# A change to a kernel

A Trainium2 kernel in Tile. Each change is traced through the code before it is run; then its result is given, and at the end why.

## The inputs

From the reference program:

~~~python
kernel_name = 'mk_seq_preln_d2_jaxref_r8_7569d6'
~~~

The reference program's inputs, by name, type and shape:

~~~text
L0_attn_x: float32 [4, 512, 256]
L0_attn_slope_rate: float32 [16, 1, 1]
L0_attn_W_qkvu: float32 [1024, 256]
L0_attn_W_out: float32 [256, 256]
L0_ffn_SU_ug: float32 [256]
L0_ffn_SU_dp: float32 [1024]
L0_ffn_Wscale_ug: float32 [2048]
L0_ffn_Wscale_dp: float32 [256]
L0_ffn_W_up: float32 [1024, 256]
L0_ffn_W_gate: float32 [1024, 256]
L0_ffn_W_down: float32 [256, 1024]
L1_attn_Wq: float32 [256, 256]
L1_attn_Wk: float32 [64, 256]
L1_attn_Wv: float32 [64, 256]
L1_attn_Wo: float32 [256, 256]
L1_ffn_ln_w: float32 [256]
L1_ffn_ff_ln_w: float32 [256]
L1_ffn_wq: float32 [256, 2048]
L1_ffn_wk: float32 [256, 512]
L1_ffn_wv: float32 [256, 512]
L1_ffn_wo: float32 [2048, 256]
L1_ffn_wg: float32 [256, 16]
L1_ffn_w1: float32 [16, 256, 256]
L1_ffn_w3: float32 [16, 256, 256]
L1_ffn_w2: float32 [16, 256, 256]
~~~

## The kernel

This version passes the check below. Parts that the changes do not touch are left out, as marked.

~~~python
from contextlib import ExitStack
import numpy as np
import concourse.bass as bass
import concourse.tile as tile
from concourse import mybir
from concourse._compat import with_exitstack
from concourse.masks import make_identity
F32 = mybir.dt.float32
I32 = mybir.dt.int32
AF = mybir.ActivationFunctionType
ALU = mybir.AluOpType
AX = mybir.AxisListType
P = 128
B = 4
S = 512
D = 256
NT = S // P
# ... lines 18 to 21 left out
TOP_K = 4
NEXP = 16
CAP = B * S
NSLOT = B * S * TOP_K // P + NEXP - 1
NFIRST = ((B - 1) * S * TOP_K - NEXP * (P - 1) + P - 1) // P
ROW = 288
# ... lines 28 to 94 left out
):
# ... lines 96 to 102 left out
    def open_psum(stack, name):
        pool_of["ps"] = stack.enter_context(
            tc.tile_pool(name=name, bufs=2, space=bass.MemoryType.PSUM)
# ... lines 106 to 144 left out
    def transposed_pair(dst, col, srcs, scale=None):
        pt = psum1("pt").rearrange("p (c n) -> p c n", c=KC)
        for i, src in enumerate(srcs):
            for c in range(KC):
                nc.tensor.transpose(
                    pt[:, c, i * P : (i + 1) * P], src[:, c * P : (c + 1) * P], ident
                )
        if scale is None:
# ... lines 153 to 178 left out
    def layernorm(b, pool, tag, bufs):
# ... lines 180 to 185 left out
        tiles = []
        for t in range(NT):
# ... lines 188 to 192 left out
            tiles.append(xn)
        return tiles
    def layernorm_T(b):
        tiles = layernorm(b, common, "xn", 6)
# ... lines 197 to 207 left out
    def project_tok(dst, srcT, tok, w, cols, chunks=None):
        chunks = list(range(w.shape[1])) if chunks is None else chunks
# ... lines 210 to 216 left out
    with ExitStack() as l0:
        wp = l0.enter_context(tc.tile_pool(name="w_l0", bufs=1))
        cst0 = wp.tile([P, C_L0], F32, tag="cst0", name="cst0")
        c_l0.append(cst0)
# ... lines 221 to 247 left out
        with ExitStack() as a0:
# ... lines 249 to 251 left out
            ps0 = a0.enter_context(
                tc.tile_pool(name="ps_a0", bufs=1, space=bass.MemoryType.PSUM)
# ... lines 254 to 266 left out
            xns, xnTs, kss, q2s, qds, vzs, uTs, ouTs, ssqs, invs, sms, pos, kds, sqs = (
                {} for _ in range(14)
# ... lines 269 to 285 left out
            def normal_T(b, half):
# ... lines 287 to 289 left out
                for i in range(2):
                    xn = xns.pop(b * NT + 2 * half + i)
# ... lines 292 to 329 left out
            def token_values(b, half):
# ... lines 331 to 335 left out
                for i in range(2):
# ... lines 337 to 339 left out
                    src = pv[:, i, :].rearrange("p (r e d) -> p r e d", e=2, d=16)
                    dst = vz.rearrange("p (r e) d -> p r e d", e=2)
                    for eo in range(2):
                        nc.scalar.copy(
                            dst[:, :, eo, 16 * eo : 16 * eo + 16], src[:, :, eo, :]
# ... lines 345 to 357 left out
            def scores(b, t):
# ... lines 359 to 361 left out
                for m in range(2):
                    for r in range(4):
                        rows = slice(32 * r, 32 * r + 32)
                        nc.tensor.matmul(
                            ss[r][:, m], lhsT=kss[b][rows, m, tok(t)],
                            rhs=q2s[b][rows, m, :, tok(t)], start=True, stop=True,
# ... lines 368 to 386 left out
            def next_state(b, t):
                pkv = bank("pkv")
                flat = vzs[b, t].rearrange("p h d -> p (h d)")
                for m in range(2):
                    vs = flat[:, m * 256 : (m + 1) * 256].rearrange(
                        "p (r x d) -> p r x d", x=4, d=16
                    )[:, :, 0:4:3, :]
                    nc.tensor.matmul(
# ... lines 395 to 397 left out
                        lhsT=kds[b, t][:, m * P : (m + 1) * P], rhs=vs,
# ... lines 399 to 412 left out
            def weigh0(b, t):
                po = ps0.tile([P, 512], F32, tag="po", name="po0")
                pos = po[:, :D].rearrange("p (m q) -> p m q", m=2)
                sm = sms.pop((b, t))
# ... lines 417 to 443 left out
            def square_sum(b, t):
                pq = bank("pssq")
                nc.tensor.matmul(
                    pq[:, 0:1], lhsT=sqs.pop((b, t)), rhs=ones0, start=True, stop=True
# ... lines 448 to 501 left out
            for n in range(B * NT):
# ... lines 503 to 507 left out
                elif b + 1 < B:
# ... lines 509 to 531 left out
        with ExitStack() as f0:
# ... lines 533 to 549 left out
            src, dst = wtmp, wdn
            for h in (1, 2, 4):
                sv, dv = (
                    w.rearrange("p (n two h) d -> p n two h d", two=2, h=h)
                    for w in (src, dst)
# ... lines 555 to 560 left out
                src, dst = dst, src
            wde = wp.tile([P, 8, D], F32, tag="wde", name="wde")
            for a in range(0, 8, 2):
                ph = psum1("phd").rearrange("p (i d) -> p i d", i=2)
                nc.tensor.matmul(
                    ph, lhsT=C("hpos"), rhs=src[:, a : a + 2, :], start=True, stop=True
# ... lines 567 to 604 left out
    wp4 = w4.enter_context(tc.tile_pool(name="w_a2", bufs=1))
# ... lines 606 to 618 left out
        wqs[i] = wp4.tile([P, KC, 2 * P], F32, tag="wq4", bufs=3, name="wq4")
# ... lines 620 to 624 left out
    dram = ctx.enter_context(
        tc.tile_pool(name="dram", bufs=1, space=bass.MemoryType.DRAM)
    )
    xs = dram.tile([NEXP * CAP, ROW], F32, tag="xs", name="xs")
    accs = [
        dram.tile([B * S + P, D], F32, tag=f"acc{i}", name=f"acc{i}") for i in range(2)
    ]
    lists = [dram.tile([P, 5], F32, tag=f"list{i}", name=f"list{i}") for i in range(2)]
# ... lines 633 to 637 left out
    zero = wp3.tile([P, ROW], F32, tag="zero", name="zero")
    nc.gpsimd.memset(zero, 0.0)
    def clear(rows):
        n, width = rows.shape
        nc.sync.dma_start(
            out=rows.rearrange("(n p) d -> p n d", p=P),
# ... lines 644 to 652 left out
    def rows(g):
        return slice(32 * g, 32 * g + 32)
    banks.close()
    with ExitStack() as a1:
# ... lines 657 to 660 left out
        psa = a1.enter_context(
            tc.tile_pool(name="ps_a1", bufs=7, space=bass.MemoryType.PSUM)
# ... lines 663 to 666 left out
        for i in range(2):
            v1 = ap1.tile([P, NT, 4, 32], F32, tag=f"v1_{i}", bufs=1, name=f"v1_{i}")
            nc.gpsimd.memset(v1, 1.0)
            v1s.append(v1)
        to_sums = [i + 16 if i < 16 else i for i in range(32)]
        xnTs, qp1, kr1, mT1, ao1, pv1 = ({} for _ in range(6))
        def rows_of(b):
            tiles = []
            for t in range(NT):
# ... lines 676 to 681 left out
                tiles.append(xn)
            xnTs[b] = ap1.tile([P, KC, S], F32, tag="xnT1", name="xnT1")
            return tiles
        def turn1(b, half, srcs):
            pt = unit1("pt1").rearrange("p (c n) -> p c n", c=KC)
            for i, src in enumerate(srcs):
                for c in range(KC):
                    nc.tensor.transpose(
                        pt[:, c, i * P : (i + 1) * P], src[:, c * P : (c + 1) * P], ident
# ... lines 691 to 699 left out
        def queries1(b, pair, i):
# ... lines 701 to 703 left out
            else:
                q = ap1.tile([P, S], F32, tag="qp", bufs=4, name="qp")
                nc.gpsimd.tensor_tensor(q, qparts.pop((b, pair)), part, ALU.add)
                qp1[b, pair] = q
        def keys1(b, i):
# ... lines 709 to 713 left out
            nc.gpsimd.tensor_tensor(kr1[b], kparts.pop(b), part, ALU.add)
# ... lines 715 to 740 left out
        def row_fill1(b, j, t):
            top = tops[NT * (b % 2) + t]
            for g in range(4):
                sc = unit1("sc")
                nc.tensor.matmul(
                    sc, lhsT=qp1[b, j // 2][rows(g), tok(t)],
                    rhs=kz1[b, j % 2][rows(g), :],
# ... lines 748 to 760 left out
        def col_fill1(b, j, c):
            us = [unit1("sT") for _ in range(4)]
            qr, km = qr1[b, j]
            for g in range(4):
                nc.tensor.matmul(
                    us[g], lhsT=km[rows(g), tok(c)], rhs=qr[rows(g), :],
# ... lines 767 to 772 left out
        def weigh1(b, j, c, pT):
            if c == 0:
                pv1[b, j] = psa.tile([P, 512], F32, tag="oT", bufs=1, name="oT")
            for g in range(4):
                nc.tensor.matmul(
                    pv1[b, j][rows(g), :], lhsT=v1s[b % 2][:, c, g, :],
                    rhs=pT[:, g, :], start=(c == 0), stop=(c == NT - 1),
                )
        def sums1(b, j):
# ... lines 782 to 784 left out
            nc.scalar.copy(raw, pv1.pop((b, j)))
# ... lines 786 to 815 left out
        def extra1():
            if fill1:
                fill1.pop(0)()
# ... lines 819 to 821 left out
        for k in range(-4 * NT, 4 * NT * B + 2):
# ... lines 823 to 826 left out
            if i == 3 and b + 1 < B:
                fill1.append(lambda b=b: values1(b + 1))
# ... lines 829 to 841 left out
            if held is not None:
# ... lines 843 to 848 left out
            if last is not None:
# ... lines 850 to 852 left out
            last = at + (pT,) if pT is not None else None
# ... lines 854 to 865 left out
    with ExitStack() as a2:
        a2.enter_context(tc.manual_schedule())
        rp = m1.enter_context(tc.tile_pool(name="route", bufs=1, side="right"))
        ap2 = a2.enter_context(tc.tile_pool(name="a2", bufs=2))
        units = []
        psu = a2.enter_context(
            tc.tile_pool(name="ps_a2", bufs=4, space=bass.MemoryType.PSUM)
        )
        units.append((psu, 4))
# ... lines 875 to 877 left out
        NU = 4 * B
        hTs, zs, krs, vsrs, qrs, lots, pend = ({} for _ in range(7))
        scores, probs, turned, heaps, wides, rsb, oTs, vds = ({} for _ in range(8))
        held = []
        putting_off = [False]
        def drain(fn):
            if putting_off[0]:
                held.append(fn)
            else:
                fn()
        def drain_one():
            if held:
                held.pop(0)()
        def norm_rows(b):
            hTs[b] = ap2.tile([P, KC, S], F32, tag="hT", bufs=2, name="hT")
            hn = []
            for t in range(NT):
                i = b * NT + t
                h = rp.tile([P, D], F32, tag="hn", bufs=4, name="hn")
# ... lines 897 to 900 left out
                hn.append(h)
            return hn
        def normed(b):
            zs[b] = rp.tile([P, NT, D], F32, tag="z", bufs=2, name="z")
# ... lines 905 to 910 left out
        def turn(dst, col, srcs, scale):
            pt = unit("pt").rearrange("p (c n) -> p c n", c=KC)
            for i, src in enumerate(srcs):
                for c in range(KC):
                    nc.tensor.transpose(
                        pt[:, c, i * P : (i + 1) * P], src[:, c * P : (c + 1) * P], ident
# ... lines 917 to 924 left out
        def rope_half(dst, half, w, at, hT, scale):
            pr = unit("pr")
            project(pr, w, slice(at, at + P), hT, slice(0, S))
            def leave():
                raw = ap2.tile([P, S], F32, tag="raw4", bufs=2, name="raw4")
# ... lines 930 to 936 left out
                ):
                    part = ap2.tile([P, S], F32, tag="part4", bufs=1, name="part4")
                    nc.gpsimd.tensor_tensor(part, raw, R(name), ALU.mult)
                    nc.gpsimd.tensor_tensor(dst[:, i, :], dst[:, i, :], part, op)
            drain(leave)
        def fetch_q(k):
            if k < 2 * NU:
                wqs[k] = wp4.tile([P, KC, 2 * P], F32, tag="wq4", bufs=3, name="wq4")
                nc.sync.dma_start(out=wqs[k], in_=w_q4[k % 8])
        def q_lo(k):
            if k >= 2 * NU:
                return
            qrs[k] = ap2.tile([P, 2, S], F32, tag="qr4", bufs=4, name="qr4")
            rope_half(qrs[k], 0, wqs[k], 0, hTs[k // 8], 1.0)
        def q_hi(k):
            if k >= 2 * NU:
                return
            rope_half(qrs[k], 1, wqs.pop(k), P, hTs[k // 8], 1.0)
            fetch_q(k + 3)
        def keys_lo(q):
            pend[q] = ap2.tile([P, 2, S], F32, tag="krq", bufs=1, name="krq")
            rope_half(pend[q], 0, wk4, 256 * (q % 2), hTs[q // 2], -0.125)
        def keys_hi(q):
            rope_half(pend[q], 1, wk4, 256 * (q % 2) + P, hTs[q // 2], -0.125)
        def twice(u):
            kr = ap2.tile([P, 2, S], F32, tag="kr4", bufs=2, name="kr4")
            part = slice(64 * (u % 2), 64 * (u % 2) + 64)
            for i in range(2):
                nc.sync.dma_start(
                    out=kr[64 * i : 64 * i + 64, :, :], in_=pend[u // 2][part, :, :]
                )
            krs[u] = kr
        def values(q, half):
            if half == 0:
                pend["v"] = ap2.tile([P, NT, 256], F32, tag="vs4", bufs=1, name="vs4")
            pv = unit("pv4").rearrange("p (t n) -> p t n", t=2)
            for i in range(2):
                project_tok(
                    pv[:, i, :], hTs[q // 2], tok(2 * half + i), wv4,
                    slice(256 * (q % 2), 256 * (q % 2) + 256),
                )
            vs = pend["v"]
# ... lines 979 to 998 stand in the diff
            ((0, 0, 0), (2, 0, P)),
            ((0, 1, 0), (2, 1, P)),
            ((1, 0, 0), (1, 1, 2 * P)),
        )
        PARTS = {"3": ((3, 0),), "02": ((0, 0), (2, P)), "1": ((1, 0),)}
        PHASE_OF = ("3", "3", "02", "02", "1")
        def fill(n):
            u, f = divmod(n, 5)
            if f == 0:
                for name in ("mx", "sm", "rs"):
                    lots[u, name] = ap2.tile([P, NT, 8], F32, tag=name, bufs=2, name=name)
            scs = [psu.tile([P, 512], F32, tag="sc", bufs=4, name="sc4") for _ in range(4)]
            for t, jj, at in FILLS[f]:
                w = (t + 1) * P
                for ab in range(2):
                    for s in range(4):
                        nc.tensor.matmul(
                            scs[s][:, at : at + w],
                            lhsT=qrs[2 * u + jj][rows(s), ab, tok(t)],
                            rhs=krs[u][rows(s), ab, :w],
                            start=(ab == 0), stop=(ab == 1),
                        )
            scores[n] = scs
        def least(n):
            u, f = divmod(n, 5)
            mx = lots[u, "mx"]
            probs[n] = []
            for s, sc in enumerate(scores.pop(n)):
                masked = ap2.tile([P, S], F32, tag=f"masked{s}", bufs=1, name="masked")
                for t, jj, at in FILLS[f]:
                    part = slice(at, at + (t + 1) * P)
                    i = 4 * jj + s
                    nc.vector.tensor_tensor_reduce(
                        masked[:, part], sc[:, part],
                        C("cmask")[:, S - (t + 1) * P :], 1.0, 3e38, ALU.add, ALU.min,
                        mx[:, t, i : i + 1],
                    )
                probs[n].append(masked)
# ... lines 1037 to 1045 left out
        def turn_blocks(n):
            u, f = divmod(n, 5)
            phase = PHASE_OF[f]
            if (u, phase) not in turned:
                turned[u, phase] = [
                    ap2.tile([P, 4, S], F32, tag=f"pT{g}", bufs=2, name="pT4")
                    for g in range(2)
                ]
            for s, p in enumerate(probs.pop(n)):
# ... lines 1055 to 1063 left out
        def weigh(u, phase, lo, hi):
            if lo == 0:
                heaps[u, phase] = [
                    unit("po4") for _ in range(4)
                ]
            for c in range(lo, hi):
                for a in range(4):
                    on = [
                        i for i, (t, _) in enumerate(PARTS[phase]) if 4 * t + a >= c
                    ]
                    if not on:
                        continue
                    first, last = on[0], on[-1] + 1
                    for g in range(2):
                        src = turned[u, phase][g][rows(a), :, :]
                        if len(on) == 2:
                            src = src.rearrange("p j (x n) -> p x j n", n=P)
                            src = src[:, 0:2, :, 32 * c : 32 * c + 32]
                        else:
                            at = PARTS[phase][first][1] + 32 * c
                            src = src[:, :, at : at + 32]
                        nc.tensor.matmul(
# ... lines 1086 to 1088 left out
                            lhsT=vsrs[u][rows(a), c, 64 * g : 64 * g + 64],
                            rhs=src, start=(c == 0), stop=(4 * PARTS[phase][first][0] + a == c),
                            skip_group_check=True,
                        )
        def invert(n):
            u, f = divmod(n, 5)
            if f in (1, 3, 4):
                for t, _ in PARTS[PHASE_OF[f]]:
                    nc.vector.reciprocal(lots[u, "rs"][:, t, :], lots[u, "sm"][:, t, :])
        def widen(u, t):
            wides[u, t] = ap2.tile([P, 8, 64], F32, tag="wide", bufs=2, name="wide")
# ... lines 1100 to 1102 left out
        def inverses(u, t):
            pq = unit("pq4")
            wide = wides.pop((u, t)).rearrange("p (j g) n -> p j (g n)", g=2)
            for j in range(4):
                nc.tensor.transpose(pq[:, tok(j)], wide[:, j, :], ident)
            rsb[u, t] = ap2.tile([P, S], F32, tag="rsb", bufs=2, name="rsb")
            to = rsb[u, t]
            drain(lambda: nc.scalar.copy(to, pq))
        def weighed(u, phase):
            heap = heaps.pop((u, phase))
            del turned[u, phase]
            for i, (t, _) in enumerate(PARTS[phase]):
                inv = rsb.pop((u, t)).rearrange("p (j n) -> p j n", j=4)
                oTs[u, t] = ap2.tile([P, 4, P], F32, tag="oT4", bufs=3, name="oT4")
                for a in range(4):
                    nc.vector.tensor_tensor(
                        oTs[u, t][:, :, 32 * a : 32 * a + 32],
                        heap[a][:, i * P : (i + 1) * P].rearrange("p (j n) -> p j n", j=4),
                        inv[:, :, 32 * a : 32 * a + 32], ALU.mult,
                    )
        def out_proj(u, t):
            py = unit("py4")
            oT = oTs.pop((u, t))
# ... lines 1126 to 1130 left out
            z = zs[u // 4][:, t, :]
            def leave():
                y = ap2.tile([P, D], F32, tag="y4", bufs=2, name="y4")
                nc.scalar.copy(y, py[:, :D])
                nc.gpsimd.tensor_tensor(z, z, y, ALU.add)
            drain(leave)
        def route(b):
            z = zs[b]
            st = {}
            def squares():
                ssq = stat.tile([P, NT], F32, tag="ssq", name="ssq")
                for t in range(NT):
                    junk = rp.tile([P, D], F32, tag="hn", bufs=4, name="junk")
                    nc.scalar.activation(
                        junk, z[:, t, :], AF.Square, accum_out=ssq[:, t : t + 1]
                    )
                st["ssq"] = ssq
            def root():
                st["v"] = stat.tile([P, NT], F32, tag="rt_v", name="rt_v")
                nc.gpsimd.tensor_scalar(
                    st["v"], st["ssq"], 1.0 / D, EPS_RMS, ALU.mult, ALU.add
                )
                st["y"] = stat.tile([P, NT], F32, tag="rt_y", name="rt_y")
                nc.scalar.activation(st["y"], st["v"], AF.Ln)
                nc.scalar.activation(st["y"], st["y"], AF.Exp, scale=-0.5)
            def scale():
                y, r = st["y"], stat.tile([P, NT], F32, tag="rt_r", name="rt_r")
                nc.gpsimd.tensor_tensor(r, y, y, ALU.mult)
                nc.gpsimd.tensor_tensor(r, r, st["v"], ALU.mult)
                nc.gpsimd.tensor_scalar(r, r, -0.5, 1.5, ALU.mult, ALU.add)
                nc.gpsimd.tensor_tensor(r, r, y, ALU.mult)
                st["inv"] = r
                st["hn"] = []
                for t in range(NT):
                    h = rp.tile([P, D], F32, tag="hn", bufs=4, name="hn")
                    nc.gpsimd.tensor_scalar(
                        h, z[:, t, :], st["inv"][:, t : t + 1], None, ALU.mult
                    )
                    st["hn"].append(h)
            def rows_out():
                st["hx"] = []
                for t in range(NT):
                    hx = rp.tile([P, ROW], F32, tag="hx", bufs=4, name="hx")
                    nc.gpsimd.tensor_tensor(
                        hx[:, :D], st["hn"][t], SM("ff_ln_row"), ALU.mult
                    )
                    nc.gpsimd.memset(hx[:, D + NEXP :], 0.0)
                    i = b * NT + t
                    nc.gpsimd.tensor_copy(
                        hx[:, D + NEXP : D + NEXP + 1].bitcast(I32), idt[:, i : i + 1]
                    )
                    st["hx"].append(hx)
            def turn_half(half):
                if half == 0:
                    st["h2"] = rp.tile([P, KC, S], F32, tag="h2", bufs=1, name="h2")
                turn(
                    st["h2"], 2 * half * P, st["hn"][2 * half : 2 * half + 2],
                    SM("ff_ln_w"),
                )
            def logits():
                pl = unit("pl").rearrange("p (t n) -> p t n", t=NT)
                for t in range(NT):
                    project_tok(pl[:, t, :NEXP], st["h2"], tok(t), wg, slice(0, NEXP))
                st["lg"] = rp.tile([P, NT, NEXP], F32, tag="lg", bufs=1, name="lg")
                drain(lambda: nc.scalar.copy(st["lg"], pl[:, :, :NEXP]))
                st["rank"] = rp.tile([P, NT, NEXP], F32, tag="rank", bufs=1, name="rank")
            def residual():
                for t in range(NT):
                    xi = xt[b * NT + t]
                    nc.gpsimd.tensor_tensor(xi, xi, z[:, t, :], ALU.add)
            def ranks(half):
                ts = slice(2 * half, 2 * half + 2)
                shape = [P, 2, NEXP, NEXP]
                lg = st["lg"][:, ts, :]
                mine = lg.unsqueeze(3).to_broadcast(shape)
                other = lg.unsqueeze(2).to_broadcast(shape)
                both = rp.tile([P, 2, S], F32, tag="h2", bufs=1, name="both")
                above, same = (
                    both[:, i, :].rearrange("p (t e f) -> p t e f", e=NEXP, f=NEXP)
                    for i in range(2)
                )
                nc.vector.tensor_tensor(above, other, mine, ALU.is_gt)
                nc.vector.tensor_tensor(same, other, mine, ALU.is_equal)
                sv = same.rearrange("p t e f -> p t (e f)")
# ... lines 1215 to 1223 left out
            def gates():
                lg = st["lg"]
                sel = rp.tile([P, NT, NEXP], F32, tag="selx", bufs=1, name="selx")
                nc.vector.tensor_scalar(sel, st["rank"], float(TOP_K), None, ALU.is_lt)
                mx = stat.tile([P, NT], F32, tag="mx", name="mx")
                nc.vector.tensor_reduce(mx, lg, AX.X, ALU.max)
                ex = rp.tile([P, NT, NEXP], F32, tag="ex", bufs=1, name="ex")
                nc.vector.tensor_tensor(
                    ex, lg, mx.unsqueeze(2).to_broadcast([P, NT, NEXP]), ALU.subtract
                )
                nc.scalar.activation(ex, ex, AF.Exp)
                st["ex"], st["sel"] = ex, sel
            def shares():
                ex, sel = st["ex"], st["sel"]
                nc.vector.tensor_tensor(ex, ex, sel, ALU.mult)
                den = stat.tile([P, NT], F32, tag="den", name="den")
                nc.vector.tensor_reduce(den, ex, AX.X, ALU.add)
                rden = stat.tile([P, NT], F32, tag="rden", name="rden")
                nc.vector.reciprocal(rden, den)
                for t in range(NT):
                    nc.gpsimd.tensor_scalar(
                        st["hx"][t][:, D : D + NEXP], ex[:, t, :], rden[:, t : t + 1],
                        None, ALU.mult,
                    )
            def places():
                sel = st["sel"]
                pc = unit("pc").rearrange("p (t n) -> p t n", n=NEXP)
                for t in range(NT):
                    for u in range(t + 1):
                        nc.tensor.matmul(
                            pc[:, t, :], lhsT=C("tri") if u == t else ones,
                            rhs=sel[:, u, :], start=(u == 0), stop=(u == t),
                        )
                for u in range(NT):
                    nc.tensor.matmul(
                        pc[:, NT, :], lhsT=ones, rhs=sel[:, u, :],
                        start=(u == 0), stop=(u == NT - 1),
                    )
                pos = rp.tile([P, NT, NEXP], F32, tag="pos", bufs=1, name="pos")
                nc.vector.tensor_tensor(
                    pos, pc[:, :NT, :], run.unsqueeze(1).to_broadcast([P, NT, NEXP]),
                    ALU.add,
                )
                nc.vector.tensor_tensor(run, pc[:, NT, :], run, ALU.add)
                st["pos"] = pos
            def choose():
                eq = rp.tile([P, TOP_K, NT, NEXP], F32, tag="eq", bufs=1, name="eq")
                for k in range(TOP_K):
                    nc.vector.tensor_scalar(
                        eq[:, k], st["rank"], float(k), None, ALU.is_equal
                    )
                nc.vector.tensor_tensor(
                    eq, eq, st["pos"].unsqueeze(1).to_broadcast([P, TOP_K, NT, NEXP]),
                    ALU.mult,
                )
                at = rp.tile([P, TOP_K, NT], F32, tag="at", bufs=1, name="at")
                nc.vector.tensor_reduce(at, eq, AX.X, ALU.add)
                st["at"] = rp.tile([P, TOP_K, NT], I32, tag="ati", bufs=2, name="ati")
                nc.vector.tensor_copy(st["at"], at)
            def scatter(t, k):
                ins = nc.gpsimd.indirect_dma_start(
                    out=xs[:, :],
                    out_offset=bass.IndirectOffsetOnAxis(
                        ap=st["at"][:, k, t : t + 1], axis=0
                    ),
                    in_=st["hx"][t][:, :],
                    in_offset=None,
                )
                tc.declare_no_dep(ins.ins, group="scatter", reason="rows of their own")
                tc.declare_no_dep(ins.ins, group="last", reason="rows of their own")
                tc.declare_no_dep(ins.ins, group="reads", reason="rows of full tiles")
                tc.add_to_no_dep_group("last" if b == B - 1 else "scatter", ins.ins)
                scattered[b == B - 1].append(ins.ins.name)
                nc.gpsimd.memset(gap, 0.0)
            def turned_both():
                turn_half(1)
                routed.append(b)
            pause = (False, lambda: None)
            return [
                (False, squares), (False, root), (False, scale), (False, rows_out),
                (False, residual), (True, lambda: turn_half(0)), (True, turned_both),
                (True, logits), (False, lambda: ranks(0)), pause, (False, lambda: count(0)),
# ... lines 1306 to 1313 stand in the diff
        valid = wp1.tile([P, NSLOT], I32, tag="valid", name="valid")
        wats = wp1.tile([P, NSLOT], I32, tag="wats", name="wats")
        wrows = wp1.tile([P, NEXP], I32, tag="wrows", name="wrows")
        place = wp1.tile([P, NEXP], F32, tag="place", name="place")
        goes = wp1.tile([P, NSLOT], I32, tag="goes", name="goes")
        taken = wp1.tile([P, NEXP], F32, tag="taken", name="taken")
        nc.gpsimd.iota(goes, [[0, NSLOT]], base=B * S, channel_multiplier=1)
        nc.vector.memset(taken, 0.0)
        def plan_tiles(phase):
            lo, hi = PHASES[phase]
            pos = C("iota")
            def small(name, n=NEXP):
                return rp.tile([P, n], F32, tag=name, name=name)
            cnt, tiles, first = small("cnt"), small("tiles"), small("first")
            nc.vector.tensor_scalar(cnt, C("e16"), -float(CAP), 1.0, ALU.mult, ALU.add)
            nc.vector.tensor_tensor(cnt, cnt, run, ALU.add)
            cube = rp.tile([P, NEXP, NEXP], F32, tag="cube", name="cube")
            wide = [P, NEXP, NEXP]
            some = cnt
            if phase == 0:
                some = small("some")
                nc.vector.tensor_scalar(some, cnt, 0.5 - P, None, ALU.add)
            nc.vector.tensor_tensor(
                cube, some.unsqueeze(2).to_broadcast(wide),
                C("m128").unsqueeze(1).to_broadcast(wide), ALU.is_gt,
            )
            nc.vector.tensor_reduce(tiles, cube, AX.X, ALU.add)
            nc.vector.tensor_tensor(tiles, tiles, taken, ALU.subtract)
            nc.vector.tensor_tensor(
                cube, C("before").rearrange("p (e f) -> p e f", f=NEXP),
                tiles.unsqueeze(1).to_broadcast(wide), ALU.mult,
            )
            nc.vector.tensor_reduce(first, cube, AX.X, ALU.add)
            mine, past = small("mine"), small("past")
            nc.vector.tensor_scalar(mine, first, pos, None, ALU.is_le)
            nc.vector.tensor_tensor(past, first, tiles, ALU.add)
            nc.vector.tensor_scalar(past, past, pos, None, ALU.is_gt)
            nc.vector.tensor_tensor(mine, mine, past, ALU.mult)
            if phase == 0:
# ... lines 1353 to 1360 left out
                nc.vector.tensor_tensor(
                    cube, C("before").rearrange("p (e f) -> p e f", f=NEXP),
                    used.unsqueeze(1).to_broadcast(wide), ALU.mult,
                )
                nc.vector.tensor_reduce(ahead, cube, AX.X, ALU.add)
# ... lines 1366 to 1369 left out
                nc.vector.tensor_tensor(place, place, ahead, ALU.add)
            info = rp.tile([P, 5, NEXP], F32, tag="info", name="info")
            off = small("off")
            if phase == 0:
                nc.vector.tensor_scalar(off, first, -1.0, None, ALU.mult)
            else:
                nc.vector.tensor_tensor(off, taken, first, ALU.subtract)
            nc.vector.tensor_scalar(off, off, float(P), None, ALU.mult)
            nc.vector.tensor_copy(info[:, 0, :], C("e16"))
            nc.vector.tensor_scalar(info[:, 1, :], C("e16"), float(CAP), None, ALU.mult)
            nc.vector.tensor_tensor(info[:, 1, :], info[:, 1, :], off, ALU.add)
            nc.vector.tensor_tensor(info[:, 2, :], cnt, off, ALU.subtract)
            nc.vector.tensor_scalar(info[:, 3, :], place, float(WIDE), None, ALU.mult)
            nc.vector.tensor_tensor(
                info[:, :4, :], info[:, :4, :],
                mine.unsqueeze(1).to_broadcast([P, 4, NEXP]), ALU.mult,
            )
            nc.vector.scalar_tensor_tensor(
                info[:, 4, :], place, pos, C("e16"), ALU.is_equal, ALU.mult
            )
            tab = small("tab", 5)
            nc.vector.memset(tab, 0.0)
            nc.vector.tensor_reduce(tab[:, :5], info, AX.X, ALU.add)
            at128 = small("at128", 1)
            nc.vector.tensor_scalar(at128, pos, float(P), None, ALU.mult)
            nc.vector.tensor_tensor(tab[:, 1:2], tab[:, 1:2], at128, ALU.add)
            nc.vector.tensor_tensor(tab[:, 2:3], tab[:, 2:3], at128, ALU.subtract)
            nc.sync.dma_start(out=lists[phase], in_=tab)
            nc.sync.dma_start(
                out=tall[:, lo:hi, :],
                in_=lists[phase][: hi - lo, :].unsqueeze(0).to_broadcast([P, hi - lo, 5]),
            )
            nc.vector.tensor_copy(starts[:, lo:hi], tall[:, lo:hi, 1])
            nc.vector.tensor_scalar(
                valid[:, lo:hi], tall[:, lo:hi, 2], C("iota"), None, ALU.is_gt
            )
            nc.vector.tensor_copy(wats[:, lo:hi], tall[:, lo:hi, 3])
            if phase == 0:
                nc.vector.tensor_scalar(
# ... lines 1409 to 1419 stand in the diff
                        piece()
                        break
                else:
                    return
        def fresh(b):
            hn = []
            return [
                (False, lambda: hn.extend(norm_rows(b))),
                (False, lambda: normed(b)),
                (True, lambda: turn(hTs[b], 0, hn[:2], SM("ln_w"))),
                (True, lambda: turn(hTs[b], 2 * P, hn[2:], SM("ln_w"))),
            ]
        start = fresh(0)
        for i in (0, 2, 3):
            start[i][1]()
        keys_lo(0)
        keys_hi(0)
        twice(0)
        q_lo(0)
        q_hi(0)
        twice(1)
        q_lo(1)
# ... lines 1442 to 1448 stand in the diff
            u, f = divmod(n, 5)
            v = u - 1
            on = u < NU
            q = u // 2 + 1
            putting_off[0] = on
            if made < B and u >= 4 * made - 2 and (made < 2 or made - 2 in routed):
                soon.extend(fresh(made))
                made += 1
            if u % 2 == 1 and q < 2 * B and f == 0:
                soon.append((True, lambda q=q: keys_lo(q)))
                soon.append((True, lambda q=q: keys_hi(q)))
                soon.append((False, lambda q=q: twice(2 * q)))
                soon.append((True, lambda q=q: values(q, 0)))
                soon.append((True, lambda q=q: values(q, 1)))
            if u % 4 == 0 and f == 4 and 0 < u < 4 * B:
                later.extend(route(u // 4 - 1))
                if u // 4 == B - 1:
# ... lines 1466 to 1474 stand in the diff
                widen(u, 3)
            if f == 0 and v >= 0:
                widen(v, 0)
                widen(v, 2)
            if f == 1 and v >= 0:
# ... lines 1480 to 1491 stand in the diff
                    inverses(v, 2)
                if f == 1:
                    out_proj(v, 3)
                    inverses(v, 1)
                if f == 2:
                    out_proj(v, 0)
                    out_proj(v, 2)
                if f == 3:
                    out_proj(v, 1)
            if on:
                if f == 1:
                    q_lo(2 * u + 2)
                if f == 2:
                    q_hi(2 * u + 2)
                if f == 3:
                    q_lo(2 * u + 3)
                    q_hi(2 * u + 3)
# ... lines 1509 to 1522 stand in the diff
                weigh(v, "1", 0, 8)
# ... lines 1524 to 1531 stand in the diff
        a2.close()
        w4.close()
        m1.enter_context(tc.manual_schedule())
        ep = m1.enter_context(tc.tile_pool(name="m1", bufs=2))
        pse = m1.enter_context(
            tc.tile_pool(name="ps_m1", bufs=1, space=bass.MemoryType.PSUM)
        )
        units.append((pse, 2))
        xin, hTs_, aTs, pas, gates_, w_at = ({} for _ in range(6))
        wp = w4.enter_context(tc.tile_pool(name="w_exp", bufs=1))
        wall = wp.tile([P, NEXP * WIDE], F32, tag="wall", name="wall")
        def fetch_weights(k):
            row = nc.values_load(
                wrows[0:1, k : k + 1], engines=[mybir.EngineType.SP],
                skip_runtime_bounds_check_because="an expert's number times 128",
            )
            ins = nc.sync.dma_start(
                out=wall[:, k * WIDE : (k + 1) * WIDE], in_=w_exp[bass.ds(row, P), :]
            )
            tc.declare_no_dep(ins.ins, group="uses", reason="of places read before")
        def matmul_expert(i, out, lhsT, at, n, **kw):
            ins = nc.tensor.matmul(
                out, lhsT=lhsT, rhs=wall[:, bass.ds(w_at[i] + at, n)], **kw
            )
            if i < NEXP:
                tc.add_to_no_dep_group("uses", ins.ins)
        def fetch_rows(i):
            x_at = nc.values_load(
                starts[0:1, i : i + 1], engines=[mybir.EngineType.SP],
                skip_runtime_bounds_check_because="a tile's start lies among the rows",
            )
            xin[i] = ep.tile([P, ROW], F32, tag="xin", bufs=4, name="xin")
            ins = nc.sync.dma_start(out=xin[i], in_=xs[bass.ds(x_at, P), :])
            if i < NFIRST:
                tc.declare_no_dep(ins.ins, group="last", reason="rows of full tiles")
                tc.add_to_no_dep_group("reads", ins.ins)
            for name in scattered[i >= NFIRST] if i in (0, NFIRST) else ():
                tc.add_manual_dep(
# ... lines 1570 to 1573 left out
                    reason="rows that the reads may take",
# ... lines 1575 to 1608 left out
            nc.vector.tensor_tensor(a, ph[:, D:], g, ALU.mult)
            pas[i] = a
        def turn_hidden(i):
            pt = pse.tile([P, 512], F32, tag="pa", name="pa")
            pt = pt[:, : 2 * P].rearrange("p (c n) -> p c n", c=2)
            for c in range(2):
                nc.tensor.transpose(pt[:, c, :], pas[i][:, c * P : (c + 1) * P], ident)
            aTs[i] = ep.tile([P, 2, P], F32, tag="aTx", name="aTx")
            nc.scalar.copy(aTs[i], pt)
        def give(i):
            py = pse.tile([P, 512], F32, tag="pyx", name="pyx")[:, :D]
            for c in range(2):
                matmul_expert(
                    i, py, aTs[i][:, c, :], (4 + c) * D, D,
                    start=(c == 0), stop=(c == 1),
                )
            y = ep.tile([P, D], F32, tag="yx", bufs=4, name="yx")
            nc.scalar.activation(y, py, AF.Copy, scale=gates_[i])
            nc.gpsimd.indirect_dma_start(
                out=accs[i % 2][:, :],
                out_offset=bass.IndirectOffsetOnAxis(ap=goes[:, i : i + 1], axis=0),
                in_=y[:, :],
                in_offset=None,
                compute_op=ALU.add,
            )
        fetch_weights(0)
        for i in range(3):
            fetch_rows(i)
        for n in range(-2, NSLOT + 1):
            if 0 <= n + 1 < NSLOT:
                hidden(n + 1)
                if n + 2 < NEXP:
                    fetch_weights(n + 2)
            if 0 <= n + 2 < NSLOT:
                address(n + 2)
                turn_in(n + 2)
            if 0 <= n < NSLOT:
                turn_hidden(n)
            if 0 <= n - 1 < NSLOT:
# ... lines 1648 to 1655 stand in the diff
        for b in range(B):
            for i, acc in enumerate(accs):
                sums[b, i] = sp.tile([P, NT, D], F32, tag=f"sum{b}{i}", name="sum")
                nc.sync.dma_start(
                    out=sums[b, i],
                    in_=acc[b * S : (b + 1) * S, :].rearrange("(t p) d -> p t d", p=P),
                )
        for b in range(B):
            nc.vector.tensor_tensor(sums[b, 0], sums[b, 0], sums[b, 1], ALU.add)
            for t in range(NT):
                nc.vector.tensor_tensor(
                    sums[b, 0][:, t, :], sums[b, 0][:, t, :], xt[b * NT + t], ALU.add
                )
            nc.sync.dma_start(
                out=out[b].rearrange("(t p) d -> p t d", p=P), in_=sums[b, 0]
            )
def _constants():
    f = np.float32
    p = np.arange(P)
    q = np.arange(P)[None, :]
    cst = np.zeros((P, C_N), f)
    cst[:, C_COLS["idx"]] = np.maximum(q - p[:, None], 0)
    cst[:, C_COLS["tri"]] = q >= p[:, None]
    cst[:, C_COLS["arr"]] = q + 1
    cst[:, C_COLS["bd"]] = (q // 16) == (p[:, None] // 16)
    cst[:, C_COLS["cmask"]][:, 384:] = np.where(q > p[:, None], f(1e30), f(0))
    cst[:, C_COLS["minus"]] = np.where(
        p[:, None] % 32 == [16, 1, 18, 3], f(-1), f(0)
    )
    cst[:, C_COLS["eo"]] = (p[:, None] // 16) % 2 == np.arange(2)[None, :]
    cst[:, C_COLS["karr"]] = P - (p[:, None] + 1)
    e = np.arange(NEXP)
    cst[:, C_COLS["iota"]] = p[:, None]
    cst[:, C_COLS["e16"]] = e
    cst[:, C_COLS["m128"]] = P * e
    cst[:, C_COLS["before"]] = (e[None, :] < e[:, None]).reshape(1, -1)
    had = np.ones((1, 1), f)
    while had.shape[0] < P:
        had = np.block([[had, had], [had, -had]])
# ... lines 1695 to 1812 left out
def kernel(**inputs):
# ... lines 1814 to 1817 left out
    for name, a in _arrays(inputs).items():
        a = np.ascontiguousarray(a)
        arrays[f"in_{name}_dram"] = a
        args.append(
            nc.dram_tensor(
# ... lines 1823 to 1825 left out
    args.append(nc.dram_tensor("out_0_dram", (B, S, D), F32, kind="ExternalOutput").ap())
# ... lines 1827 to 1830 left out
~~~

## The check

Each version is built for the chip and then run in the instruction-level simulator with its race detector on. The run must end, and the outputs must be finite and agree with the reference within bounds. A version can fail by a data race, a semaphore race, a deadlock, NaN or inf, wrong values, a read of memory that it has not written, or a refusal by the build. The simulator fills memory that was never written with NaN and refuses most reads of bytes that still belong to an earlier tile. Tile gives a tile its slot at its first write; tiles of one tag take their slots in the order in which the code first writes them, while other ready work may be reordered; a deadlock over slots is found when the kernel is built. The race detector takes semaphore waits and drains, with what follows from them, as order. Queue order serves between TensorE's matmuls and transposes, except in the row-tile case below; on another engine it does not order a compute instruction's write after an earlier compute instruction's read, whatever the distance. It also counts as data races, when nothing orders them, two engines on one PSUM bank and 32-partition quadrant, reads included; two matmuls from different row tiles of one tiling mode into one bank and quadrant; and two Pool instructions in which different Q7 cores both read or both write the same 16 partitions, the cores being counted from each operand's start partition. A wait on an engine's compute instruction covers its earlier compute instructions. Most reads of SBUF or PSUM bytes last written under another tensor's name are refused, padding included.

## Change 1, to the kernel above

~~~diff
--- before.py
+++ after.py
@@ -979,20 +979,19 @@
             def leave():
                 nc.scalar.copy(vs[:, 2 * half : 2 * half + 2, :], pv)
                 if half == 1:
-                    vd = dram.tile([S, 256], F32, tag="vd", bufs=2, name="vd")
-                    nc.sync.dma_start(
-                        out=vd.rearrange("(t p) d -> p t d", p=P), in_=vs
-                    )
+                    vd = dram.tile([2, 32, 16, P], F32, tag="vd", bufs=2, name="vd")
+                    for p2 in range(2):
+                        for cc in range(4):
+                            nc.sync.dma_start(
+                                out=vd[p2, :, cc:16:4, :],
+                                in_=vs[rows(cc), :, P * p2 : P * p2 + P],
+                            )
                     vds[q] = vd
             drain(leave)
-        def spread(u):
-            vsr = ap2.tile([P, 16, P], F32, tag="vsr", bufs=2, name="vsr")
-            src = vds[u // 2][:, P * (u % 2) : P * (u % 2) + P]
-            for a in range(4):
-                nc.sync.dma_start(
-                    out=vsr[rows(a), :, :], in_=src.rearrange("(c i) d -> i c d", i=32)
-                )
-            vsrs[u] = vsr
+        def spread(u, a):
+            if a == 0:
+                vsrs[u] = ap2.tile([P, 16, P], F32, tag="vsr", bufs=2, name="vsr")
+            nc.sync.dma_start(out=vsrs[u][rows(a), :, :], in_=vds[u // 2][u % 2])
         FILLS = (
             ((3, 0, 0),),
             ((3, 1, 0),),
@@ -1306,8 +1305,7 @@
                 (False, lambda: ranks(1)), pause, (False, lambda: count(1)),
                 (False, gates), pause, (False, shares), (True, places), (False, choose),
             ] + [
-                (False, lambda t=t: [scatter(t, k) for k in range(TOP_K)])
-                for t in range(NT)
+                (None, lambda t=t, k=k: scatter(t, k)) for t in range(NT) for k in range(TOP_K)
             ]
         tall = wp1.tile([P, NSLOT, 5], F32, tag="tall", name="tall")
         starts = wp1.tile([P, NSLOT], I32, tag="starts", name="starts")
@@ -1409,11 +1407,13 @@
                     wrows, tall[:, :NEXP, 4], float(P), None, ALU.mult
                 )
         scattered = ([], [])
-        soon, later, routed = [], [], []
-        def extras(plain, banked):
-            left = {False: plain, True: banked}
+        soon, later, thin, routed = [], [], [], []
+        def extras(plain, banked, scatters=0):
+            left = {False: plain, True: banked, None: scatters}
+            while later and later[0][0] is None:
+                thin.append(later.pop(0))
             while True:
-                for queue in (soon, later):
+                for queue in (thin, soon, later):
                     if queue and left[queue[0][0]] > 0:
                         kind, piece = queue.pop(0)
                         left[kind] -= 1
@@ -1442,7 +1442,8 @@
         q_hi(1)
         values(0, 0)
         values(0, 1)
-        spread(0)
+        for a in range(4):
+            spread(0, a)
         normed(0)
         made = 1
         for n in range(5 * NU + 4):
@@ -1466,9 +1467,13 @@
                     later.append((False, lambda: plan_tiles(0)))
             if on and u % 2 == 0 and u > 0 and f == 0:
                 twice(u + 1)
-                spread(u)
-            if on and u % 2 == 0 and f == 2:
-                spread(u + 1)
+            if on and u % 2 == 0:
+                if u > 0 and f < 4:
+                    spread(u, f)
+                if f == 4:
+                    spread(u + 1, 0)
+            elif on and f < 3:
+                spread(u, f + 1)
             if 0 < n <= 5 * NU:
                 invert(n - 1)
             if f == 4 and on:
@@ -1480,12 +1485,10 @@
                 widen(v, 1)
             if on:
                 fill(n)
-            if f < 2 and v >= 0:
-                weighed(v, ("3", "02")[f])
+            if f < 3 and v >= 0:
+                weighed(v, ("3", "02", "1")[f])
             if 0 < n <= 5 * NU:
                 turn_blocks(n - 1)
-            if f == 2 and v >= 0:
-                weighed(v, "1")
             if v >= 0:
                 if f == 0:
                     inverses(v, 0)
@@ -1509,14 +1512,14 @@
                 if f == 4:
                     inverses(u, 3)
                 least(n)
-                if f == 4:
-                    extras(0, 2)
-                for i in ("..0123", "..0.123", ".0.12.3", "0.1.23", ".0.1.23")[f]:
+                if f in (0, 4):
+                    extras(0, 1 if f == 0 else 2)
+                for i in ("..0.123", "..0.123", ".0.123", "0.1.23", ".0.1.23")[f]:
                     drain_one() if i == "." else exps(n, int(i))
             while held:
                 drain_one()
             putting_off[0] = False
-            extras(2 if f in (2, 3) else 1, 2 if f in (2, 3) else 0)
+            extras(2 if f in (2, 3) else 1, 1 if f in (2, 3) else 0, 1)
             if f == 0 and v >= 0:
                 weigh(v, "02", 0, 12)
             if f == 1 and v >= 0:
@@ -1524,8 +1527,8 @@
                 del vsrs[v]
             if f == 4 and on:
                 weigh(u, "3", 0, 16)
-        while soon or later:
-            extras(9, 9)
+        while soon or later or thin:
+            extras(9, 9, 9)
         pieces = [piece for _, piece in route(B - 1)]
         pieces.pop(0)()
         pieces = pieces + [lambda: plan_tiles(1)]
@@ -1648,8 +1651,9 @@
                 give(n - 1)
             if 3 <= n + 3 < NSLOT:
                 fetch_rows(n + 3)
-            if pieces and n >= 0:
-                pieces.pop(0)()
+            for _ in range(2 if len(pieces) < 18 else 1):
+                if pieces and n >= 0:
+                    pieces.pop(0)()
         w4.close()
         sp = m1.enter_context(tc.tile_pool(name="sums", bufs=1))
         sums = {}
~~~

### Trace

1. Hunks in order.
- Hunk 1: DRAM tile `vd` goes from [S,256] to [2,32,16,P], filled by 8 DMAs per q; `spread(u, a)` makes one DMA into 32 rows of tag `vsr` (bufs=2).
- Hunk 2: four scatter pieces of kind False become sixteen of kind `None`, one per (t,k); they read `hx` and `ati`.
- Hunk 3: `extras` gains the queue `thin` and a scatter budget.
- Hunk 4: the prologue calls `spread(0, a)` four times.
- Hunk 5: later spreads are cut into one DMA per step.
- Hunk 6: `weighed(v, "1")` moves ahead of `turn_blocks` at f=2.
- Hunk 7: a banked extra is added at f=0, the banked budget at f=2,3 falls to 1, and the exps pattern changes; one scatter is allowed per step.
- Hunk 8: the final loop also drains `thin`.
- Hunk 9: in the expert loop, two pieces per trip once `len(pieces) < 18`.

2. Layout of `vd`. The old `vsr[i, c, d]` was row 32c+i. Token s sits at t=s//128, p=s%128, so c=4t+cc with p=32cc+i. The new write `vd[p2, :, cc:16:4, :]` takes c = cc, cc+4, cc+8, cc+12 for t=0..3. For cc=3 these are 3,7,11,15. Both sides have shape [32,4,128]. The eight writes cover 2·32·16·128 elements, which is the whole tile. The read `vds[u // 2][u % 2]` is [32,16,128], matching `vsrs[u][rows(a), :, :]`. The partition is dim 0 on the SBUF side, as the Trainium skill's DMA page requires. Values are unchanged.

3. Is each `vsr` whole before `weigh(u, "3", 0, 16)` at f=4? Even u>0: `spread(u, f)` at f=0..3 gives a=0..3. Odd u: a=0 at f=4 of u-1, then `spread(u, f + 1)` at f=0..2 gives a=1..3. Last, u=15: a=0 at u=14, f=4. Slots: vsr(u-1) is last read by `weigh(v, "1", 0, 8)` at f=1 of u. At f=4 of u only vsr(u) is live, so vsr(u+1) has the other slot. At f=0 of an even u, vsr(u-2) ended at f=1 of u-1. Two slots suffice.

4. Is `vds[q]` set before `spread(2q, 0)` at f=0 of u=2q, under the smaller banked budget? Take u=1, q=1. f=0 pre: `keys_lo`. f=2 post (2,1): `keys_hi`, then `twice`. f=3: `values(1,0)`. f=4 pre (0,2): `values(1,1)`. Its `leave` is emptied in that step. `vds[1]` exists at u=2, f=0, with one step to spare.

5. Hunk 6. `weighed(v, "1")` needs `rsb[v, 1]`, made by `inverses(v, 1)` at f=1, and the heap of phase "1", made at f=1 by `weigh(v, "1", 0, 8)`. Tag `oT4` holds (v,0), (v,2) and (v,1) at f=2, which is three of bufs=3. `out_proj(v, 3)` consumed its tile at f=1. The move closes.

6. Scatter timing. `route(0)` joins `later` at u=4, f=4. Its trips:
- u4 f4: squares.
- u5: f0 root; f1 scale; f2 rows_out (after keys_hi and twice); f3 residual; f4 pre values1 and turn_half(0).
- u6: f0 pre `turned_both`, so `routed` holds 0; f1 `fresh(2)` joins `soon` and `norm_rows(2)` runs; f2 normed and one turn; f3 the second turn; f4 pre logits, post ranks(0).
- u7: f0 pause; f1 count(0); f2 ranks(1); f3 pause and count(1); f4 gates.
- u8: f0 pause; f1 shares; f2 places, choose, and then the first scatter, as `left[None]` is 1.
`fresh(2)` is done before `keys_lo(4)` at u=7, so that part holds.

7. After that only one scatter goes per step, in `for t ... for k` order. Scatter counts done at the end of the post extras: u8 f2: 1, f3: 2, f4: 3, u9 f0: 4, f1: 5, f2: 6. The sixteenth falls at u11 f2. The last read of route 0's `hx[1]` is the eighth scatter, at u9 f4; of `hx[2]`, the twelfth, at u10 f3; of `hx[3]`, the sixteenth.

8. `route(1)` joins `later` at u=8, f=4, no longer behind the scatters, since `thin.append(later.pop(0))` has moved them aside. Post at u8 f4: squares. u9 f0: root. f1: scale. f2 (2,1,1): one scatter, keys_hi, twice, and then the remaining plain budget takes `rows_out` of route 1.

9. What does that `rows_out` need? It runs `hx = rp.tile([P, ROW], F32, tag="hx", bufs=4, name="hx")` four times and writes each with `nc.gpsimd.tensor_tensor(hx[:, :D], ...)`. The four slots belong to route 0's `hx[0..3]`. Six scatters have been written, so only `hx[0]` has had its last reader. The new tile for t=1 needs the slot of route 0's `hx[1]`, whose third and fourth scatters are written at u9 f3 and f4.

10. Can the scatters come ahead of that write? Both are on GpSimd: the tensor_tensor is a Pool instruction and `nc.gpsimd.indirect_dma_start` is issued from the Pool queue. The section opens with `a2.enter_context(tc.manual_schedule())`, and `drain`, `held` and the exps pattern only make sense if the written order is kept. The Pool write then waits for a slot that is freed by a DMA behind it in the same queue. That is a cycle: the tile waits for the release, the release for scatters seven and eight, and those for the Pool stream to pass the tile's write. The old queue kept all scatters of route 0 before `route(1)`'s pieces, which prevented this. The body of `manual_schedule` does not appear; if it let ready scatters overtake, the cycle would dissolve.

11. Does the estimate in step 6 carry the finding by a narrow margin? To be free by u9 f2 the sixteenth scatter would need the first at about u6 f2, but logits come only at u6 f4 and many pieces follow. The margin is large; the cycle does not hang on one miscounted step. `ati` (bufs=2) and `h2` are not at issue: `choose` of route 1 allocates the second `ati` slot.

12. Hunk 9. `route(3)` has 19 pieces and 16 scatters; one is popped, and `plan_tiles(1)` is added: 35. One each for n=0..17 leaves 17, then two each through n=26. NFIRST = 4239//128 = 33, and `fetch_rows(33)` runs at n=30, after the last piece. This closes.

13. Weighing. The `vd` relayout, the spreads, the weighed move and the tail loop all close. The one fault is the `hx` tag of four slots, with scatters of route 0 written after the first writes of route 1's `hx`. Under written order it is met whenever the kernel is built, before any simulation. The forecast is a deadlock over slots found by the build.

Verdict before the run: it deadlocks (chance of passing: 14 in 100).

### Result

The version deadlocked.

~~~text
DeadlockException: Deadlock detected!
Tile hx_11081 (needed by I-11082, InstTensorTensor from kernel.py::1173) is waiting for a slot of tag 'hx' (without tag= or offset=, a tile's tag is its name) of pool 'route' (bufs=4); all of that tag's slots are held by hx_11077, hx_8389, hx_8393, hx_8397.
Tile wq4_11729 (needed by I-11730, InstDMACopy from kernel.py::945) is waiting for a slot of tag 'wq4' (without tag= or offset=, a tile's tag is its name) of pool 'w_a2' (bufs=3); all of that tag's slots are held by wq4_10442, wq4_11023, wq4_11131.
If the tiles on a line above must be live at the same time, raise bufs= for their tag or give some of them another tag.
  line 1831, in kernel: with tile.TileContext(nc) as tc:
~~~

## Trying a fix

Steps 9 and 10 found it: `hx_11077` is route 1's first tile, `hx_11081` its second, and the other holders are route 0's three. A repair must write `thin`'s scatters before these tiles; doing so in `rows_out` needs no SBUF. The `wq4` wait is likely a consequence.

~~~diff
--- before.py
+++ after.py
@@ -1168,4 +1168,6 @@
                     st["hn"].append(h)
             def rows_out():
+                while thin:
+                    thin.pop(0)[1]()
                 st["hx"] = []
                 for t in range(NT):
~~~

Every older scatter is in `thin` or already written when `rows_out` runs, since `later` is first in, first out. The ten left at u9 f2 now precede the new `hx` writes, while the six before them stay one per step. Later pieces keep their places, so `fresh(3)` still precedes `q_lo(24)`. The main risk is another fault behind this one, such as PSUM slots under the altered extras; their deferred units appear to stay within bounds. Chance of passing: 77 in 100.

The patched version passed the check.

The pass confirms that writing a batch's remaining scatters before the next `rows_out` cures the deadlock; the patched version was not run on a chip. It gives up part of the spreading: for routes 0 and 1, six scatters go one per step and ten in one burst. The forecast's bound on PSUM units rested on left-out lines; the build and the run settle it. The tail loop and the spreads were not tested alone. The try's word "must" is too strict: the message also names a larger `bufs` for the tag, which would need SBUF that the printed lines do not account for.

## Why change 1 failed

A tile waits for a slot of its tag until the slot's old readers are done; under written order those readers must come first when they are on the engine that writes the tile. The message shows the wait and the four holders of the slots. Before the change the scatter pieces stood in `later` ahead of the next route's pieces, so each batch's scatters were written before the next `rows_out`. `thin.append(later.pop(0))` took that order away.

On a chip. The build stops while the instructions are being ordered, so no program exists and nothing reaches a chip.

The trace in hindsight. The forecast was right. Steps 7 to 10 decided it, and their count holds. Step 4's "one step to spare" overstates the margin: `values(1,1)` runs at u=1, f=4 and `spread(2, 0)` at u=2, f=0, the very next step. Step 10 rested on the unprinted body of `manual_schedule`; the result settles that the scatters did not overtake the tile's write. Step 12's tail count (35 pieces, done at n=26, before the fetch of rows 33 at n=30) also holds. The trace did not foresee the `wq4` line, which did not show again in the patched version.

To carry over. Where the written order is kept and queued readers of a pooled tile, on the engine that writes the tag's tiles, are moved to later steps, count at each first write of the next round the tiles of that tag with such readers still unwritten, the new one included: they must not exceed `bufs`.
